# A change to a kernel

A Trainium2 kernel in raw Bass. Each change is traced through the code before it is run; then its result is given, and at the end why.

## The inputs

The reference program's inputs, by name, type and shape:

~~~text
L0_attn_hidden_states: float32 [2, 512, 512]
L0_attn_w_q: float32 [512, 4096]
L0_attn_w_k: float32 [512, 1024]
L0_attn_w_v: float32 [512, 1024]
L0_attn_w_o: float32 [4096, 512]
L0_ffn_codebook: float32 [8192, 8]
L0_ffn_idx_gate: int32 [1376, 64]
L0_ffn_idx_up: int32 [1376, 64]
L0_ffn_idx_down: int32 [512, 172]
L1_attn_qkv_w: float32 [12288, 512]
L1_attn_out_w: float32 [512, 4096]
L1_attn_gate_w: float32 [4096, 512]
L1_attn_norm_w: float32 [4096]
L1_ffn_w_gate: int32 [1376, 512]
L1_ffn_w_up: int32 [1376, 512]
L1_ffn_w_down: int32 [512, 1376]
L1_ffn_scale_gate: float32 []
L1_ffn_scale_up: float32 []
L1_ffn_scale_down: float32 []
~~~

## The kernel

This version passes the check below. Parts that the changes do not touch are left out, as marked.

~~~python
from contextlib import ExitStack
import concourse.bass as bass
from concourse import mybir
F32 = mybir.dt.float32
F32R = mybir.dt.float32r
I32 = mybir.dt.int32
BF16 = mybir.dt.bfloat16
F16 = mybir.dt.float16
AX = mybir.AxisListType
U32 = mybir.dt.uint32
ALU = mybir.AluOpType
ACT = mybir.ActivationFunctionType
P = 128
TOK = 1024
SEQ = 512
TILES = TOK // P
D = 512
KB = D // P
# ... lines 19 to 21 left out
FF = 1376
FT = (FF + P - 1) // P
FLAST = FF - (FT - 1) * P
CODE = 8
# ... lines 26 to 35 left out
S_AT = [(2, 256), (2, 0), (1, 0), (0, 0)]
# ... lines 37 to 70 left out
        if not last and s in (1, 2, 7):
# ... lines 72 to 90 left out
def build(nc, x, w_q, w_k, w_v, w_o, codebook, idx, qkv_w, out_w, gate_w, norm_w, decay,
          wf_gate, wf_up, wf_down, scales, out, wdram, phases="ABCD"):
    ctx = ExitStack()
    with ctx:
        def sb(name, shape, dt=F32):
            return ctx.enter_context(nc.sbuf_tensor(name, shape, dt))
        def sem(name):
            return ctx.enter_context(nc.semaphore(name))
# ... lines 99 to 111 left out
        codes_at = sb("codes_at", [P, 2, D // CODE], U32)
        gathered_rows = sb("gathered_rows", [P, 2, D])
# ... lines 114 to 117 left out
        banks = [ctx.enter_context(nc.psum_tensor(f"bank{i}", [P, 512], F32)) for i in range(8)]
# ... lines 119 to 142 left out
        consts_ready = sem("consts_ready")
        may_load = sem("may_load")
        x_loaded = sem("x_loaded")
        block = ctx.enter_context(nc.Block())
        engines = {k: [] for k in ("sync", "gpsimd", "scalar", "vector", "tensor")}
        def norm_stage(n, ready_waits, normalise, turn, store=None):
            stat = sem(f"stat{n}")
            dev = sem(f"dev{n}")
            rs = sem(f"rs{n}")
            normed = sem(f"normed{n}")
            turned = sem(f"turned{n}")
            hi = sem(f"x_hi_done{n}")
            lo = sem(f"x_ready{n}")
            def vector(e):
                ready_waits(e)
                if normalise:
# ... lines 159 to 166 left out
                    for i in range(TILES):
                        e.tensor_scalar(acc[:, i, :], acc[:, i, :], mean_var[:, i, 0:1], rstd[:, i:i + 1],
                                        ALU.subtract, ALU.mult).then_inc(normed, 1)
                if turn:
                    for i in range(TILES):
                        e.wait_ge(hi, i + 1)
                        at = slice(i * P, (i + 1) * P)
                        e.tensor_tensor(x_lo[:, :, at], banks[i % 2][:].rearrange("p (a b) -> p a b", a=KB),
                                        x_hi[:, :, at].bitcast(F32), ALU.subtract).then_inc(lo, 1)
            def scalar(e):
                if normalise:
                    e.wait_ge(stat, 2 * TILES)
                    e.activation(deviation[:], mean_var[:, :, 1], ACT.Sqrt, bias=eps[:]).then_inc(dev, 1)
                if turn:
                    for i in range(TILES):
                        e.wait_ge(turned, i + 1)
                        at = slice(i * P, (i + 1) * P)
                        e.activation(x_hi[:, :, at], banks[i % 2][:].rearrange("p (a b) -> p a b", a=KB),
                                     ACT.Copy).then_inc(hi, 1)
            def tensor(e):
# ... lines 187 to 191 left out
                for i in range(TILES):
                    if normalise:
                        e.wait_ge(normed, i + 1)
                    if i >= 2:
                        e.wait_ge(lo, i - 1)
# ... lines 197 to 200 left out
            def sync(e):
                if store is not None:
                    stored = sem("stored")
# ... lines 204 to 206 left out
                    e.wait_ge(stored, 16 * TILES)
# ... lines 208 to 210 left out
            engines["sync"].append(sync)
            return lo
        def start_sync(e):
            e.dma_start(acc[:], x.rearrange("(t p) d -> p t d", p=P)).then_inc(x_loaded, 16)
        const_step = sem("const_step")
        def start_gpsimd(e):
# ... lines 217 to 220 left out
            e.affine_select(out=identity[:], in_=identity[:], compare_op=ALU.not_equal, fill=1.0, base=0,
                            pattern=[[-1, P]], channel_multiplier=1).then_inc(const_step, 1)
            e.affine_select(out=mask[:, SEQ - P:SEQ], in_=mask[:, SEQ - P:SEQ], compare_op=ALU.is_ge, fill=NEG,
                            base=0, pattern=[[-1, P]], channel_multiplier=1).then_inc(const_step, 1)
            e.iota(row_number[:], pattern=[[P, HI_BLOCKS]], base=0, channel_multiplier=1,
                   allow_small_or_imprecise_dtypes=True).then_inc(const_step, 1)
            e.iota(entry_number[:], pattern=[[1, LO]], base=0, channel_multiplier=0,
                   allow_small_or_imprecise_dtypes=True).then_inc(const_step, 1)
# ... lines 229 to 234 stand in the diff
            e.matmul(out_ap, l_hi, r_hi, start=start, stop=False)
            e.matmul(out_ap, l_hi, r_lo, start=False, stop=False)
            return e.matmul(out_ap, l_lo, r_hi, start=False, stop=stop)
        if "A" in phases:
            cut_r, cut_f, close = arenas("a", 27136, 8736)
            W_SHAPE = {"k": (KB, P), "v": (KB, P), "q": (KB, GROUP * P), "o": (GROUP, D)}
            stage = {k: cut_f(*s) for k, s in W_SHAPE.items()}
# ... lines 242 to 244 left out
            v_hi, v_lo = cut_r(TILES, P), cut_r(TILES, P)
# ... lines 246 to 259 left out
            w_loaded = {k: sem(f"w{k}_loaded") for k in "kvqo"}
            w_hi_done = {k: sem(f"w{k}_hi_done") for k in "kvqo"}
            w_ready = {k: sem(f"w{k}_ready") for k in "kvqo"}
            unit_made, unit_hi, unit_out = sem("unit_made"), sem("unit_hi"), sem("unit_out")
            scores_made, masked, neg_done = sem("scores_made"), sem("masked"), sem("neg_done")
            exp_done, inv_done, probs_ready = sem("exp_done"), sem("inv_done"), sem("probs_ready")
            t_made, t_hi, t_out = sem("t_made"), sem("t_hi"), sem("t_out")
            pv_made, pv_hi, pv_out = sem("pv_made"), sem("pv_hi"), sem("pv_out")
            S_BANK, T_BANK, O_BANK, U_BANK = 0, 3, 5, 6
# ... lines 269 to 291 left out
            def a_sync(e):
                def load(k, g):
                    e.dma_start(stage[k], w_src[k](g)).then_inc(w_loaded[k], 16)
                for k in "kvqo":
                    load(k, 0)
                def body(g, first, last):
                    if last:
                        return
                    for k in "kvqo":
                        e.wait_ge(w_ready[k], g + 1)
                        load(k, g + 1)
# ... lines 303 to 305 left out
            def a_tensor(e):
                def product(kind, bank, item, waits=None):
# ... lines 308 to 335 left out
                def run(g, first, last, tail=False):
                    for item, seen, base, plan, n in where(g, first, last, tail):
                        k = item[0]
                        if cnt.kind(item) == "unit":
# ... lines 340 to 342 left out
                            if k == "K" and item[1] == 0:
                                e.wait_ge(w_ready["k"], g + 1)
                            if k == "V" and item[1] == 0:
                                e.wait_ge(w_ready["v"], g + 1)
                            if k == "Q" and item[1] == 0:
                                e.wait_ge(w_ready["q"], g + 1)
                            if k == "X":
                                e.wait_ge(unit_out, unit_number(plan, base, ("V", item[1])))
                            if k == "O" and item[1] == 0 and item[2] == 0:
                                e.wait_ge(w_ready["o"], g + 1)
# ... lines 353 to 355 left out
                            product(k, banks[U_BANK + (u - 1) % 2], item).then_inc(unit_made, 1)
                        elif k == "S":
# ... lines 358 to 360 left out
                            if not (first and s == 0):
                                e.wait_ge(masked, (g * 8 + s) * QT)
                            for q in range(QT):
                                bank, at = S_AT[q]
# ... lines 365 to 399 left out
                e.wait_ge(x0_ready, TILES)
                groups(e, run)
                run(KV_HEADS, False, False, True)
            def a_scalar(e):
                def prep(k, g):
# ... lines 405 to 414 left out
                    e.activation(w_hi[k], stage[k], ACT.Copy).then_inc(w_hi_done[k], 1)
                def run(g, first, last, tail=False):
                    for item, seen, base, plan, n in where(g, first, last, tail):
                        k = item[0]
                        if k in ("K", "Q", "X"):
                            u = base["unit"] + seen["unit"]
                            bank = banks[U_BANK + (seen["unit"] - 1) % 2]
                            e.wait_ge(unit_made, u)
                            if k == "K":
# ... lines 424 to 426 left out
                                e.activation(k_hi[:, r], bank[:], ACT.Copy).then_inc(unit_hi, 1)
                            elif k == "Q":
# ... lines 429 to 431 left out
                                e.activation(q_hi[:, s % 2, :], bank[:], ACT.Copy, scale=SCALE).then_inc(unit_hi, 1)
# ... lines 433 to 472 left out
            def a_vector(e):
                def prep(k, g):
                    e.wait_ge(w_hi_done[k], g + 1)
                    e.tensor_tensor(w_lo[k], stage[k], w_hi[k].bitcast(F32), ALU.subtract).then_inc(w_ready[k], 1)
                def run(g, first, last, tail=False):
                    n_hi = 0
                    for item, seen, base, plan, n in where(g, first, last, tail):
# ... lines 480 to 484 left out
                        elif k in ("K", "Q", "X"):
                            n_hi += 1
                            bank = banks[U_BANK + (seen["unit"] - 1) % 2]
# ... lines 488 to 501 left out
                        elif k == "O":
                            t = item[1] * 4 + item[2]
                            e.wait_ge(unit_made, base["unit"] + seen["unit"])
                            e.tensor_tensor(acc[:, t, :], acc[:, t, :], banks[U_BANK + (seen["unit"] - 1) % 2][:],
                                            ALU.add).then_inc(unit_out, 1)
                        elif k == "S":
# ... lines 508 to 513 left out
                            for q in range(QT):
                                bank, at = S_AT[q]
                                c = slice(P_AT[q], P_AT[q] + (q + 1) * P)
                                e.tensor_tensor_reduce(probs[:, s % 2, c], banks[S_BANK + bank][:, at:at + (q + 1) * P],
                                                       mask[:, SEQ - (q + 1) * P:SEQ], 1.0, NEG, ALU.add, ALU.max,
                                                       row_max[:, s % 2, q:q + 1]).then_inc(masked, 1)
                            e.wait_ge(masked, (n_s + 1) * QT)
                            e.tensor_scalar(neg_max[:, s % 2, :], row_max[:, s % 2, :], -1.0, None,
                                            ALU.mult).then_inc(neg_done, 1)
# ... lines 523 to 552 left out
                    prep(k, 0)
                groups(e, run)
                run(KV_HEADS, False, False, True)
            engines["sync"].append(a_sync)
            engines["scalar"].append(a_scalar)
            engines["vector"].append(a_vector)
            engines["tensor"].append(a_tensor)
            a_units = cnt.base(KV_HEADS, "unit") + 4
# ... lines 561 to 580 stand in the diff
                        e.wait_ge(idx_loaded[k], (t + 1) * 16)
                        if not first:
                            e.wait_ge(written[k], t * 16)
                        for c in range(N_CODES):
# ... lines 585 to 602 stand in the diff
                body(FT - 1, False, True)
            engines["gpsimd"].append(gather_gpsimd)
        def mlp(name, ready, coded):
            if coded:
                cut_r, cut_f, (cut_b, cut_h), close = arenas(name, 10240, 9600, 6200)
            else:
                cut_r, cut_f, close = arenas(name, 10240, 5120)
            g_hi, g_lo = cut_r(2, KB, P), cut_r(2, KB, P)
            u_hi, u_lo = cut_r(2, KB, P), cut_r(2, KB, P)
            d_hi, d_lo = cut_r(2, D), cut_r(2, D)
            h_hi, h_lo = cut_r(2, TOK), cut_r(2, TOK)
            stage = [cut_f(3, D), cut_f(3, D)]
            gate = cut_f(2, SEQ)
            inner = cut_f(2, SEQ)
            if coded:
                ROUND = SEQ // P
                ROUNDS = KB * (P // CODE) // ROUND
                NIDX = ROUND * ROUNDS
                book = cut_f(HI_BLOCKS, LO * CODE)
                rest = cut_f(2, HI_BLOCKS * LO * CODE)
                parts = [cut_b(HI_BLOCKS, LO * CODE) for _ in range(3)]
                row_hot = cut_b(2, HI_BLOCKS, SEQ)
                spread = cut_h(2, SEQ)
                hi_half = cut_h(NIDX)
                identity_h = cut_h(P)
                codes_d, hi_int, lo_int = (cut_f(NIDX) for _ in range(3))
                entry_hot = cut_f(NIDX, LO)
                lo_f = cut_f(NIDX)
                masked_f = cut_f(2, SEQ)
# ... lines 632 to 649 stand in the diff
            def late(n, k):
                return not isinstance(n, int) or n >= k
            def sync(e):
                def load(t, par, m):
                    rows = t * P if isinstance(t, int) else e.snap(t * P)
                    tiles2 = t * 2 if isinstance(t, int) else e.snap(t * 2)
                    now = t if isinstance(t, int) else e.snap(t)
# ... lines 657 to 663 stand in the diff
                        e.wait_ge(s["w_made"] if coded else s["w_ready"], left)
                        e.sem_inc(may_load, 1)
                    if not is_int(t, 0):
                        e.wait_ge(s["loaded"], so_far)
                    e.wait_ge(ready, 1)
# ... lines 669 to 681 stand in the diff
                                    w.rearrange("(c p) n -> p c n", p=P)[:, :, bass.ds(rows, m)]).then_inc(done, 16)
                    e.dma_start(stage[par][0:m, 2, :].bitcast(I32), wf_down[bass.ds(rows, m), :]).then_inc(done, 16)
                if not coded:
                    e.dma_start(scale_sb[:], scales.to_broadcast([P, 3])).then_inc(s["scales_loaded"], 16)
                else:
                    e.wait_ge(ready, 1)
                    e.dma_start(book, codebook.rearrange("(b p l) k -> p b (l k)", p=P, l=LO)
                                ).then_inc(pick["book_loaded"], 16)
                tiles(e, load)
            per_load = 16 if coded else 48
            def dest(k, par, lo):
                return {0: (g_hi, g_lo), 1: (u_hi, u_lo), 2: (d_hi, d_lo)}[k][lo][:, par]
# ... lines 694 to 697 left out
            def source(k, par, m):
                b = banks[T_BANK + (par + k) % 2][:] if coded else stage[par][:, k, :].bitcast(I32)
                return width(k, m, b if k == 2 else b.rearrange("p (a b) -> p a b", a=KB))
            def scale_of(k, m):
                return scale_sb[0:(m if k == 2 else P), k:k + 1]
            def next_of(t, par, m):
                if is_int(t, FT - 1):
                    return None
                return t + 1, 1 - par, P
            def tensor(e):
# ... lines 708 to 717 stand in the diff
                        src = down_rows[:, c * P:(c + 1) * P] if k == 2 else stage[par][:, k, c * P:(c + 1) * P]
                        x_ = e.transpose(banks[T_BANK + (par + k) % 2][:, c * P:(c + 1) * P], src, identity[:])
                    x_.then_inc(s["w_made"], 1)
                def gather(t, par):
                    def spread_rows(q):
                        if late(t * ROUNDS + q, 2):
                            e.wait_ge(pick["spread_copied"], t * ROUNDS + q - 1)
                        for g in range(ROUND):
                            c = q * ROUND + g
                            x_ = e.matmul(banks[U_BANK + q % 2][:, g * P:(g + 1) * P],
                                          hi_half[:, c:c + 1].to_broadcast([P, P]), identity_h, start=True, stop=True)
                        x_.then_inc(pick["spread_made"], 1)
                    def pick_rows(q):
                        e.wait_ge(pick["hot"], t * ROUNDS + q + 1)
                        if late(t * ROUNDS + q, 2):
                            e.wait_ge(pick["masked"], t * ROUNDS + q - 1)
                        for g in range(ROUND):
                            for b in range(HI_BLOCKS):
                                for n, part in enumerate(parts):
                                    x_ = e.matmul(banks[G_BANK + q % 2][:, g * P:(g + 1) * P],
                                                  row_hot[:, q % 2, b, g * P:(g + 1) * P], part[:, b, :],
                                                  start=(b == 0 and n == 0), stop=(b == HI_BLOCKS - 1 and n == 2))
                        x_.then_inc(pick["picked"], 1)
                    e.wait_ge(pick["codes_ready"], t + 1)
                    for q in range(2):
                        if not is_int(t, 0):
                            e.wait_ge(s["inner_done"], t * 2 - 1 + q)
# ... lines 745 to 748 left out
                        down_tile(t - 2, par, P, 2)
                        down_tile(t - 2, par, P, 3)
                    if not is_int(t, 0):
                        e.wait_ge(s["silu_done"], t * 2)
                    for q in range(ROUNDS):
                        pick_rows(q)
                        if q + 2 < ROUNDS:
# ... lines 756 to 767 stand in the diff
                            e.wait_ge(pick["spread_copied" if k else "masked"], (t + 1) * ROUNDS)
                        if not coded and not is_int(t, 0):
                            e.wait_ge(s[out_], t * 2 + half - 1)
                        for c in range(KB):
                            x_ = three(e, banks[bank + half][0:m, :], hi[:, par, c, 0:m], lo[:, par, c, 0:m],
                                       x_hi[:, c, r], x_lo[:, c, r], c == 0, c == KB - 1)
                        x_.then_inc(s[made], 1)
# ... lines 775 to 783 stand in the diff
                    three(e, banks[D_BANK + i % D_RING][:], h_hi[0:m, par, r], h_lo[0:m, par, r], d_hi[0:m, par, :],
                          d_lo[0:m, par, :], True, True).then_inc(s["down_made"], 1)
                def down(t, par, m):
                    for i in range(TILES):
# ... lines 788 to 793 stand in the diff
                    up(t, par, m, 1)
                    if coded and nxt:
                        gather(*nxt[0:2])
                    elif not is_int(t, 0):
                        down(t - 1, 1 - par, P)
                e.wait_ge(ready, TILES)
                if coded:
                    gather(0, 0)
                tiles(e, body)
                down(FT - 1, 0, FLAST)
            def scalar(e):
                def part(k, t, par, m):
                    if coded:
                        e.wait_ge(s["w_made"], t * 3 + k + 1)
                    elif k == 0:
                        e.wait_ge(s["loaded"], (t + 1) * per_load)
                    if not (isinstance(t, int) and t < 2):
                        if k < 2:
                            e.wait_ge(s["u_made"], (t - 1) * 2)
                        else:
                            e.wait_ge(s["down_made"], (t - 1) * TILES)
                    e.activation(width(k, m, dest(k, par, 0)), source(k, par, m), ACT.Copy,
                                 scale=1.0 if coded else scale_of(k, m)).then_inc(s["w_hi_done"], 1)
                def silu(t, par, m, half):
                    e.wait_ge(s["g_made"], t * 2 + half + 1)
                    if not is_int(t, 0):
                        e.wait_ge(s["inner_done"], t * 2 + half - 1)
                    e.activation(gate[0:m, half, :], banks[G_BANK + half][0:m, :], ACT.Silu).then_inc(s["silu_done"], 1)
                def high(t, par, m, half):
                    e.wait_ge(s["inner_done"], t * 2 + half + 1)
                    if not (isinstance(t, int) and t < 2):
                        e.wait_ge(s["down_made"], (t - 1) * TILES)
                    r = slice(half * SEQ, (half + 1) * SEQ)
                    e.activation(h_hi[0:m, par, r], inner[0:m, half, :], ACT.Copy).then_inc(s["h_hi_done"], 1)
                def spread_copies(t, rounds):
                    for q in rounds:
                        e.wait_ge(pick["spread_made"], t * ROUNDS + q + 1)
                        if late(t * ROUNDS + q, 2):
                            e.wait_ge(pick["hot"], t * ROUNDS + q - 1)
                        e.activation(spread[:, q % 2, :], banks[U_BANK + q % 2][:], ACT.Copy
                                     ).then_inc(pick["spread_copied"], 1)
# ... lines 835 to 840 stand in the diff
                    elif coded:
                        part(2, t, par, P)
                    silu(t, par, m, 1)
                    high(t, par, m, 0)
                    if nxt and coded:
                        spread_copies(nxt[0], range(2))
                    high(t, par, m, 1)
# ... lines 848 to 854 stand in the diff
                if not coded:
                    e.wait_ge(s["scales_loaded"], 16)
                else:
                    spread_copies(0, range(ROUNDS))
                for k in range(2 if coded else 3):
                    part(k, 0, 0, P)
                tiles(e, body)
            def vector(e):
                def part(k, t, par, m):
                    e.wait_ge(s["w_hi_done"], t * 3 + k + 1)
                    e.scalar_tensor_tensor(out=width(k, m, dest(k, par, 1)), in0=source(k, par, m),
                                           scalar=1.0 if coded else scale_of(k, m),
                                           in1=width(k, m, dest(k, par, 0)).bitcast(F32), op0=ALU.mult,
                                           op1=ALU.subtract).then_inc(s["w_ready"], 1)
                def mult(t, par, m, half):
                    e.wait_ge(s["silu_done"], t * 2 + half + 1)
                    e.wait_ge(s["u_made"], t * 2 + half + 1)
                    if not is_int(t, 0):
                        e.wait_ge(s["h_ready"], t * 2 + half - 1)
                    e.tensor_tensor(inner[0:m, half, :], gate[0:m, half, :], banks[U_BANK + half][0:m, :],
                                    ALU.mult).then_inc(s["inner_done"], 1)
                def low(t, par, m, half):
                    r = slice(half * SEQ, (half + 1) * SEQ)
                    e.wait_ge(s["h_hi_done"], t * 2 + half + 1)
                    e.tensor_tensor(h_lo[0:m, par, r], inner[0:m, half, :], h_hi[0:m, par, r].bitcast(F32),
                                    ALU.subtract).then_inc(s["h_ready"], 1)
                def add_tile(t, i):
                    e.wait_ge(s["down_made"], t * TILES + i + 1)
                    e.tensor_tensor(acc[:, i, :], acc[:, i, :], banks[D_BANK + i % D_RING][:],
                                    ALU.add).then_inc(s["down_out"], 1)
                def add(t):
                    for i in range(TILES):
                        add_tile(t, i)
                def split_book():
                    left = book.rearrange("p a b -> p (a b)")
                    e.wait_ge(pick["book_loaded"], 16)
                    for n in range(3):
                        flat = parts[n].rearrange("p a b -> p (a b)")
                        e.tensor_copy(flat, left).then_inc(pick["book_part"], 1)
                        e.wait_ge(pick["book_part"], 2 * n + 1)
                        if n < 2:
                            e.tensor_tensor(rest[:, n, :], left, flat, ALU.subtract).then_inc(pick["book_part"], 1)
                            e.wait_ge(pick["book_part"], 2 * n + 2)
                            left = rest[:, n, :]
                def split_codes(t):
                    e.wait_ge(pick["codes_loaded"], (t + 1) * 16)
                    if not is_int(t, 0):
                        e.wait_ge(pick["reduced"], t * ROUNDS)
                    e.tensor_scalar(hi_int.bitcast(I32), codes_d.bitcast(I32), LO.bit_length() - 1, None,
                                    ALU.logical_shift_right).then_inc(pick["codes_split"], 1)
                    e.tensor_scalar(lo_int.bitcast(I32), codes_d.bitcast(I32), LO - 1, None,
                                    ALU.bitwise_and).then_inc(pick["codes_split"], 1)
                    e.wait_ge(pick["codes_split"], t * 3 + 2)
                    e.tensor_copy(hi_half, hi_int.bitcast(I32))
                    e.tensor_copy(lo_f, lo_int.bitcast(I32)).then_inc(pick["codes_split"], 1)
                    e.wait_ge(pick["codes_split"], t * 3 + 3)
                    e.tensor_tensor(entry_hot, lo_f.unsqueeze(2).to_broadcast([P, NIDX, LO]),
                                    entry_number[:].unsqueeze(1).to_broadcast([P, NIDX, LO]), ALU.is_equal
                                    ).then_inc(pick["codes_ready"], 1)
                def gather(t, par, lows=None):
                    def hot(q):
                        e.wait_ge(pick["spread_copied"], t * ROUNDS + q + 1)
                        if late(t * ROUNDS + q, 2):
                            e.wait_ge(pick["picked"], t * ROUNDS + q - 1)
# ... lines 919 to 921 left out
                        x_.then_inc(pick["hot"], 1)
                    def take(q):
                        e.wait_ge(pick["picked"], t * ROUNDS + q + 1)
                        if late(t * ROUNDS + q, 2):
                            e.wait_ge(pick["reduced"], t * ROUNDS + q - 1)
                        e.tensor_tensor(masked_f[:, q % 2, :].rearrange("p (a b) -> p a b", b=CODE),
                                        banks[G_BANK + q % 2][:].rearrange("p (a b) -> p a b", b=CODE),
                                        entry_hot.rearrange("p a b -> p (a b)")[:, q * ROUND * LO:(q + 1) * ROUND * LO]
                                        .unsqueeze(2).to_broadcast([P, ROUND * LO, CODE]), ALU.mult
                                        ).then_inc(pick["masked"], 1)
                        e.wait_ge(pick["masked"], t * ROUNDS + q + 1)
                        w = ROUND * CODE
                        e.tensor_reduce(down_rows[:, q * w:(q + 1) * w].rearrange("p (g k) -> p g k", g=ROUND),
                                        masked_f[:, q % 2, :].rearrange("p (g l k) -> p g k l", g=ROUND, l=LO),
                                        AX.X, ALU.add).then_inc(pick["reduced"], 1)
                    for q in range(2):
                        hot(q)
                        if lows is not None:
                            lows(q)
                    for q in range(ROUNDS):
                        if late(t, 2) and q < TILES:
                            add_tile(t - 2, q)
# ... lines 944 to 955 stand in the diff
                        part(1, *nxt)
                    elif coded:
                        part(2, t, par, P)
                    mult(t, par, m, 1)
                    if nxt and coded:
                        gather(nxt[0], nxt[1], lambda half: low(t, par, m, half))
                        return
                    low(t, par, m, 0)
                    low(t, par, m, 1)
                    if not is_int(t, 0):
                        add(t - 1)
                    if nxt:
                        part(2, *nxt)
                if coded:
# ... lines 970 to 983 left out
        if "B" in phases:
            coded_out = mlp("code", x1_ready, True)
            x2_ready = norm_stage(2, lambda e: e.wait_ge(coded_out, FT * TILES), True, "C" in phases,
                                  out if "C" not in phases else None)
        if "C" in phases:
# ... lines 989 to 1009 left out
            c = {k: sem(f"c_{k}") for k in
# ... lines 1011 to 1014 left out
            c_loaded = {k: sem(f"c_w{k}_loaded") for k in LIN}
            c_hi_done = {k: sem(f"c_w{k}_hi_done") for k in LIN}
            c_ready = {k: sem(f"c_w{k}_ready") for k in LIN}
# ... lines 1018 to 1054 left out
            def c_tensor(e):
# ... lines 1056 to 1116 left out
                def body(h, first, last):
                    step(h, 0, True, h * 2, not first, not first)
                    step(h, 1, True, h * 2 + 1, True, not first)
                e.wait_ge(x2_ready, TILES)
# ... lines 1121 to 1128 left out
            def c_scalar(e):
# ... lines 1130 to 1137 left out
                def unit(k, n, b):
# ... lines 1139 to 1149 left out
                    if k in "kq":
                        hi = {"k": k_h, "q": q_h}[k][:, b, :]
# ... lines 1152 to 1154 left out
                        e.activation(hi, dst, ACT.Copy).then_inc(c["part_hi"], 1)
# ... lines 1156 to 1203 left out
                def body(h, first, last):
                    step(h, 0, h * 2, True, not first, first, last)
                    step(h, 1, h * 2 + 1, True, True, first, last)
# ... lines 1207 to 1214 left out
            def c_vector(e):
                def low(k, n, b):
                    i = "kq".index(k)
                    hi = {"k": k_h, "q": q_h}[k][:, b, :]
                    lo = {"k": k_l, "q": q_l}[k][:, b, :]
                    e.wait_ge(c["part_hi"], n * 2 + i + 1)
                    e.tensor_tensor(lo, whole[k], hi.bitcast(F32), ALU.subtract).then_inc(c["part_ready"], 1)
# ... lines 1222 to 1225 left out
                def scores_scaled(m):
                    for i, (at, w, blocks) in enumerate(S_PIECES):
# ... lines 1228 to 1230 left out
                        for j, col in blocks:
                            n = SEQ - j * P
                            e.tensor_tensor(s_f[:, at + col:at + col + n], banks[S_B + i][:, col:col + n],
                                            dec[:, 0:n], ALU.mult).then_inc(c["s_scaled"], 1)
# ... lines 1235 to 1247 left out
                def add(o, p, i):
                    e.wait_ge(c["o_made"], o * 4 + i + 1)
                    t = p * 4 + i
                    e.tensor_tensor(proj[:, t, :], proj[:, t, :], banks[O_B][:], ALU.add).then_inc(c["o_added"], 1)
# ... lines 1252 to 1274 left out
                def body(h, first, last):
                    step(h, 0, h * 2, True, not first, not first)
                    step(h, 1, h * 2 + 1, True, True, not first)
# ... lines 1278 to 1289 left out
            def c_gpsimd(e):
                def low(k, h):
                    e.wait_ge(c_hi_done[k], h + 1)
                    e.tensor_tensor(c_lo[k], c_stage[k], c_hi[k].bitcast(F32), ALU.subtract).then_inc(c_ready[k], 1)
# ... lines 1294 to 1302 left out
                def body(h, first, last):
                    if not first:
                        low("g", h)
                        square_sum(h * 2 - 1, 1)
                    decays(h)
                    if not last:
                        low("k", h + 1)
                        low("q", h + 1)
                    square_sum(h * 2, 0)
                    if not last:
                        low("v", h + 1)
                    low("o", h)
# ... lines 1315 to 1353 left out
def host_arrays(inputs):
# ... lines 1355 to 1359 left out
    down = np.pad(a["L0_idx_down"], ((0, 0), (0, pad // CODE))).reshape(KB, P, FT, P // CODE)
    idx = np.stack([tiles_of_rows(a["L0_idx_gate"]), tiles_of_rows(a["L0_idx_up"]),
# ... lines 1362 to 1378 left out
def kernel(**inputs):
# ... lines 1380 to 1386 left out
    for name in _INS:
        a = _np.ascontiguousarray(laid[name])
        arrays[f"in_{name}_dram"] = a
        args.append(nc.dram_tensor(f"in_{name}_dram", a.shape, _mybir.dt.from_np(a.dtype), kind="ExternalInput").ap())
# ... lines 1391 to 1395 left out
~~~

## The check

Each version is built for the chip and then run in the instruction-level simulator with its race detector on. The run must end, and the outputs must be finite and agree with the reference within bounds. A version can fail by a data race, a semaphore race, a deadlock, NaN or inf, wrong values, a read of memory that it has not written, or a refusal by the build. The simulator fills memory that was never written with NaN and refuses most reads of bytes that still belong to an earlier tile.

## Change 1, to the kernel above

~~~diff
--- before.py
+++ after.py
@@ -229,6 +229,15 @@
             e.wait_ge(const_step, 7)
             e.memset(stats[:, 0, 0:1], 0.0).then_inc(consts_ready, 1)
         engines["sync"].append(start_sync)
+        if "B" in phases:
+            idx_loaded = [sem(f"idx_loaded{k}") for k in range(2)]
+            def load_idx(e, k, t):
+                e.dma_start(codes_at[:, k, :].bitcast(I32), idx[bass.ts(t, 1), k, :, :].rearrange("a p c -> (a p) c")
+                            ).then_inc(idx_loaded[k], 16)
+            def first_codes(e):
+                load_idx(e, 0, 0)
+                load_idx(e, 1, 0)
+            engines["gpsimd"].append(first_codes)
         engines["gpsimd"].append(start_gpsimd)
         x0_ready = norm_stage(0, lambda e: None, False, True)
         def three(e, out_ap, l_hi, l_lo, r_hi, r_lo, start, stop):
@@ -561,20 +570,17 @@
             x1_ready = norm_stage(1, lambda e: e.wait_ge(unit_out, a_units), True, "B" in phases,
                                  out if "B" not in phases else None)
         if "B" in phases:
-            idx_loaded = [sem(f"idx_loaded{k}") for k in range(2)]
             gathered = [sem(f"gathered{k}") for k in range(2)]
             written = [sem(f"written{k}") for k in range(2)]
             N_CODES = D // CODE
             paced = sem("paced")
             def gather_gpsimd(e):
-                def load_idx(k, t):
-                    e.dma_start(codes_at[:, k, :].bitcast(I32), idx[bass.ts(t, 1), k, :, :].rearrange("a p c -> (a p) c")
-                                ).then_inc(idx_loaded[k], 16)
                 def write(k, t):
                     e.wait_ge(gathered[k], (t + 1) * 16 * N_CODES)
                     e.dma_start(wdram[bass.ts(t * 2 + k, 1), :, :].rearrange("a p c -> (a p) c"),
                                 gathered_rows[:, k, :]).then_inc(written[k], 16)
                 def body(t, first, last):
+                    m = FLAST if last else P
                     for k in range(2):
                         if not first:
                             e.wait_ge(paced, t * 2 + k)
@@ -585,18 +591,16 @@
                             if c == 0:
                                 e.tensor_tensor(pool_pace[:, k:k + 1], eps[0:1, :], eps[0:1, :],
                                                 ALU.add).then_inc(paced, 1)
-                            e.indirect_dma_start(gathered_rows[:, k, c * CODE:(c + 1) * CODE], None, codebook,
-                                                 bass.IndirectOffsetOnAxis(ap=codes_at[:, k, c:c + 1], axis=0)
+                            e.indirect_dma_start(gathered_rows[0:m, k, c * CODE:(c + 1) * CODE], None, codebook,
+                                                 bass.IndirectOffsetOnAxis(ap=codes_at[0:m, k, c:c + 1], axis=0)
                                                  ).then_inc(gathered[k], 16)
                         if k:
                             write(k - 1, t)
                             if not last:
-                                load_idx(k - 1, t + 1)
+                                load_idx(e, k - 1, t + 1)
                     write(1, t)
                     if not last:
-                        load_idx(1, t + 1)
-                for k in range(2):
-                    load_idx(k, 0)
+                        load_idx(e, 1, t + 1)
                 body(0, True, False)
                 with e.Fori(1, FT - 1) as t:
                     body(t, False, False)
@@ -632,18 +636,21 @@
                 down_rows = cut_f(D)
                 pick = {k: sem(f"pick_{k}") for k in
                         ("book_loaded", "book_part", "codes_loaded", "codes_split", "codes_ready",
-                         "spread_made", "spread_copied", "hot", "picked", "masked", "reduced")}
+                         "last_up", "spread_made", "spread_copied", "hot", "picked", "masked", "reduced")}
             close()
             G_BANK, U_BANK, D_BANK, T_BANK, D_RING = 0, 2, 4, 6, 4
             s = {k: sem(f"{name}_{k}") for k in
                  ("loaded", "g_made", "u_made", "silu_done", "inner_done", "h_hi_done", "h_ready",
                   "w_made", "w_hi_done", "w_ready", "down_made", "down_out", "scales_loaded")}
             def tiles(e, body):
+                pairs = (FT - 5) // 2 if coded else (FT - 3) // 2
                 body(0, 0, P)
                 body(1, 1, P)
-                with e.Fori(0, (FT - 3) // 2) as i:
+                with e.Fori(0, pairs) as i:
                     body(i * 2 + 2, 0, P)
                     body(i * 2 + 3, 1, P)
+                for t in range(2 * pairs + 2, FT - 1):
+                    body(t, t % 2, P)
                 body(FT - 1, 0, FLAST)
             def is_int(t, v):
                 return isinstance(t, int) and t == v
@@ -657,7 +664,7 @@
                     whole_tiles, left, so_far = (v if isinstance(t, int) else e.snap(v) for v in
                                                  ((t + 1) * 16, (t - 1) * 3, t * per_load))
                     if coded:
-                        for k in range(2):
+                        for k in range(1 if is_int(t, FT - 1) else 2):
                             e.wait_ge(written[k], whole_tiles)
                         e.sem_inc(may_load, 1)
                     if not (isinstance(t, int) and t < 2):
@@ -669,13 +676,17 @@
                     e.sem_inc(may_load, 1)
                     done = s["loaded"]
                     if coded:
-                        e.dma_start(stage[par][:, 0:2, :], wdram[bass.ds(tiles2, 2), :, :].rearrange("k p c -> p k c")
+                        n = 1 if is_int(t, FT - 1) else 2
+                        e.dma_start(stage[par][:, 0:n, :], wdram[bass.ds(tiles2, n), :, :].rearrange("k p c -> p k c")
                                     ).then_inc(done, 16)
                         if not is_int(t, 0):
                             e.wait_ge(pick["codes_ready"], now)
                             e.sem_inc(may_load, 1)
                         e.dma_start(codes_d.bitcast(I32), idx[bass.ds(now, 1), 2, :, :].rearrange("a p c -> (a p) c")
                                     ).then_inc(pick["codes_loaded"], 16)
+                        if is_int(t, FT - 1):
+                            e.wait_ge(written[1], whole_tiles)
+                            e.dma_start(stage[par][:, 1, :], wdram[tiles2 + 1, :, :]).then_inc(pick["last_up"], 16)
                         return
                     for k, w in enumerate((wf_gate, wf_up)):
                         e.dma_start(stage[par][:, k, :].rearrange("p (a b) -> p a b", a=KB)[:, :, 0:m].bitcast(I32),
@@ -708,10 +719,12 @@
                 def turn(k, t, par, m):
                     if k == 0:
                         e.wait_ge(s["loaded"], (t + 1) * per_load)
+                    if k == 1 and is_int(t, FT - 1):
+                        e.wait_ge(pick["last_up"], 16)
                     if not (isinstance(t, int) and 3 * t + k < 2):
                         e.wait_ge(s["w_ready"], t * 3 + k - 1)
                     if k < 2 and late(t, 2):
-                        e.wait_ge(s["down_out"], (t - 1) * TILES)
+                        e.wait_ge(s["down_out"], (t if is_int(t, FT - 1) else t - 1) * TILES)
                     if k == 2:
                         e.wait_ge(pick["reduced"], (t + 1) * ROUNDS)
                     for c in range(KB):
@@ -756,12 +769,16 @@
                             spread_rows(q + 2)
                         if late(t, 2) and q + 4 < TILES:
                             down_tile(t - 2, par, P, q + 4)
-                        if q >= ROUNDS - 2:
+                        if q >= ROUNDS - 2 and not is_int(t, FT - 1):
                             turn(q - (ROUNDS - 2), t, par, P)
-                def up(t, par, m, half):
+                    if is_int(t, FT - 1):
+                        down(t - 1, 1 - par, P)
+                        turn(0, t, par, P)
+                def up(t, par, m, half, matrices=(0, 1)):
                     r = slice(half * SEQ, (half + 1) * SEQ)
-                    for k, (hi, lo, bank, made, out_) in enumerate(
-                            ((g_hi, g_lo, G_BANK, "g_made", "silu_done"), (u_hi, u_lo, U_BANK, "u_made", "inner_done"))):
+                    for k in matrices:
+                        hi, lo, bank, made, out_ = ((g_hi, g_lo, G_BANK, "g_made", "silu_done"),
+                                                    (u_hi, u_lo, U_BANK, "u_made", "inner_done"))[k]
                         if half == 0:
                             e.wait_ge(s["w_ready"], t * 3 + k + 1)
                         if coded and half == 0:
@@ -775,9 +792,10 @@
                 def down_tile(t, par, m, i):
                     if i == 0:
                         e.wait_ge(s["w_ready"], t * 3 + 3)
-                        e.wait_ge(s["h_ready"], t * 2 + 2)
-                    if coded and i == T_BANK - D_BANK and not is_int(t, FT - 1):
-                        e.wait_ge(s["w_ready"], t * 3 + 6)
+                    if i == 0 or (is_int(t, FT - 1) and i == TILES // 2):
+                        e.wait_ge(s["h_ready"], t * 2 + (1 if is_int(t, FT - 1) and i == 0 else 2))
+                    if coded and i == T_BANK - D_BANK:
+                        e.wait_ge(s["w_ready"], t * 3 + (3 if isinstance(t, int) and t >= FT - 2 else 6))
                     if not (is_int(t, 0) and i < D_RING):
                         e.wait_ge(s["down_out"], t * TILES + i + 1 - D_RING)
                     r = slice(i * P, (i + 1) * P)
@@ -788,6 +806,14 @@
                         down_tile(t, par, m, i)
                 def body(t, par, m):
                     nxt = next_of(t, par, m)
+                    if coded and not nxt:
+                        up(t, par, m, 0, (0,))
+                        up(t, par, m, 1, (0,))
+                        turn(1, t, par, m)
+                        turn(2, t, par, m)
+                        up(t, par, m, 0, (1,))
+                        up(t, par, m, 1, (1,))
+                        return
                     up(t, par, m, 0)
                     if coded:
                         turn(2, t, par, m)
@@ -835,6 +861,16 @@
                 def body(t, par, m):
                     nxt = next_of(t, par, m)
                     silu(t, par, m, 0)
+                    if not nxt:
+                        if coded:
+                            silu(t, par, m, 1)
+                            part(1, t, par, P)
+                            part(2, t, par, P)
+                        high(t, par, m, 0)
+                        if not coded:
+                            silu(t, par, m, 1)
+                        high(t, par, m, 1)
+                        return
                     if nxt and not coded:
                         part(0, *nxt)
                         part(1, *nxt)
@@ -848,7 +884,8 @@
                     if nxt and coded:
                         spread_copies(nxt[0], range(2, ROUNDS))
                         part(0, *nxt)
-                        part(1, *nxt)
+                        if not is_int(nxt[0], FT - 1):
+                            part(1, *nxt)
                     elif nxt:
                         part(2, *nxt)
                 e.wait_ge(ready, 1)
@@ -944,12 +981,25 @@
                         take(q)
                         if q + 2 < ROUNDS:
                             hot(q + 2)
-                        if q >= ROUNDS - 2:
+                        if q >= ROUNDS - 2 and not is_int(t, FT - 1):
                             part(q - (ROUNDS - 2), t, par, P)
+                    if is_int(t, FT - 1):
+                        add(t - 1)
+                        part(0, t, par, P)
                 def body(t, par, m):
                     nxt = next_of(t, par, m)
                     if nxt and coded:
                         split_codes(nxt[0])
+                    if not nxt:
+                        if coded:
+                            part(1, t, par, P)
+                            part(2, t, par, P)
+                        for half in range(2):
+                            mult(t, par, m, half)
+                            low(t, par, m, half)
+                        if not coded:
+                            add(t - 1)
+                        return
                     mult(t, par, m, 0)
                     if nxt and not coded:
                         part(0, *nxt)
~~~

### Trace

1. Hunks in diff order.
 - `idx_loaded` and `load_idx` move up; `first_codes` queues both tile-0 loads of `codes_at` at the head of gpsimd.
 - In the gather, `m = FLAST if last else P` limits the indirect DMAs to 96 rows of `gathered_rows`/`codes_at` on the last tile.
 - New semaphore `last_up`; `tiles` runs fewer loop pairs for coded and unrolls the rest.
 - Sync's last load is split: gate rows first, then codes, then up rows under `last_up`.
 - `turn` gets the `last_up` wait and a larger `down_out` bound.
 - `gather(FT-1)` runs `down(t - 1, ...)` and `turn(0)` only; `up` takes `matrices`; `down_tile` has new bounds on `h_ready` and `w_ready`.
 - The last bodies of tensor, scalar and vector are reordered; vector's `add(t - 1)` moves into `gather`.

2. Constants: FF=1376, so FT=11, FLAST=96 and the last tile is 10 (par 0). ROUND=4, ROUNDS=4*16/4=16, TILES=8.
 - `tiles` coded: pairs=3, so 0, 1, loop 2..7, then range(8,10) gives 8 and 9, then 10.
 - Uncoded: pairs=4, loop 2..9, range(10,10) is empty, then 10.
 - Parities 8→0 and 9→1 agree. Tile 9 is now a Python integer, so `next_of` gives exactly 10 and every `is_int(..., FT - 1)` test fires. Closed.

3. `first_codes`: is `codes_at` still in other use, or a count changed? It is its own `sb` tensor, and `idx` is an input. Each `idx_loaded[k]` still gets 16 per tile. Later loads follow `write(k - 1, t)`, which waits for `gathered[k - 1]` in full, so the codes have been consumed.

4. 96-row gather: `write` still sends all 128 rows of `gathered_rows`. Are rows 96..127 unwritten? Tiles 0..9 wrote them, and gpsimd waited for tile 9's gathers before its write. They hold finite stale rows. After the transpose they become columns 96..127, and `up` uses `hi[:, par, c, 0:m]` with m=96. Completion still counts 16 per DMA: the Trainium skill says the full increment arrives whatever the shape.

5. Sync, tile 10: waits `written[0]`>=176, `w_made`>=27, `loaded`>=160. `stage[0]` was last read by turns 0 and 1 of tile 8, inside the first 27 turns, so both slots are free. The gate load makes `loaded` 176.
 - The codes load waits `codes_ready`>=10, as before.
 - The up load waits `written[1]`>=176, then fills `stage[par][:, 1, :]` from `wdram[21]`, both [128, 512]. `turn(1)` waits `last_up`>=16, which only this DMA raises. Its write-after-read is covered by the earlier `w_made` wait on the same engine.

6. Turn order and T banks. Turn number n=3t+k uses bank 6+(n%2). Tile 10: n=30 in bank 6, 31 in bank 7, 32 in bank 6.
 - Down tiles also use banks 6 and 7 (D_BANK=4, ring 4). In `gather(10)`: `down(8)`, then `down(9)`, then `turn(0)`, which waits `down_out`>=80, all of tiles 0..9. Turns 1 and 2 follow on the same queue.
 - `turn(2)` needs `w_ready`>=31 (part 0 left bank 6) and `reduced`>=176.
 - Turn 1 at bank 7 needs `w_ready`>=30. Bank 7's later occupant, `down(9)` i=7, was drained by the 80.

7. `down_tile` bounds. Tile 8, i=2: `t >= FT - 2` is false, so `w_ready`>=30: tile 9's turn 2 (n=29) was read. Tile 9, i=2: bound 30 again. Could it miss a turn of tile 10? None is issued yet. Tile 10, i=2: bound 33 covers n=31 and n=32. Kept at 6 the bound for tile 9 would have been 33 and circular; the change avoids that.
 - `h_ready` for tile 10: 21 at i=0, 22 at i=4. Tiles 0..3 read columns 0..511, which is half 0, and i=4 starts half 1. Closed.

8. Deadlock around `gather(10)`.
 - Tensor `down(9)` needs `w_ready`>=30 (part(2,9), earlier in vector's body(9)) and `h_ready`>=20. Vector runs `low(9, half)` in the first loop of its gather, needing scalar's `high(9)`. Those wait only for `inner_done` and `down_made`>=64, done in `gather(9)`.
 - Vector finishes 16 takes with `add_tile(8, 0..7)`, then `add(9)` waits `down_made` 73..80. Tensor issues these after its picks.
 - `turn(0)` then gets 80 and raises `w_made` to 31. Scalar's `part(0,10)`, last in body(9), proceeds, then vector's. `w_ready` becomes 31. No cycle.

9. Last body, coded.
 - Tensor: gate halves (`w_ready`>=31, `masked`>=176 free banks 0 and 1), turn 1, turn 2, up half 0 (`w_ready`>=32, `spread_copied`>=176), up half 1.
 - Scalar: `silu` 0 and 1 (`g_made` 21, 22; `inner_done` 19, 20 already met), parts 1 and 2, then `high` 0 and 1.
 - Vector: parts 1 and 2, then mult, low, mult, low.
 - Is part 1 blocked? It needs `w_made`>=32, and turn 1 precedes the up matmuls. Part 2 needs `w_made`>=33 and `down_made`>=72, both met independently. `mult(0)` needs `u_made`>=21; `high(0)` follows `inner_done`>=21; `low(0)` follows `h_hi_done`>=21; the second half repeats this. It drains.
 - Orders of increments agree across engines: w_hi 31, 32, 33 and h_hi 21, 22.
 - Part 1 overwrites `u_hi[0]` after `u_made`>=18 (tile 8 done); part 2 overwrites `d_hi[0]` after tile 8's downs.

10. `acc` read-after-write on VectorE: the skill says VectorE's pipeline flush does not make such a read safe without a semaphore. `add(9, i)` follows `down_made` of a matmul that waited `down_out`>=69+i, while `add(8, i)` is count 65+i. Ordered. For tile 10, bound 77+i covers count 73+i. Totals stay at 88 = FT*TILES for the norm.

11. Uncoded last body: scalar silu, high, silu, high; vector mult, low, mult, low, `add(9)`. Tensor issues both ups before `down(9)`; the ups wait only on `silu_done`/`inner_done` up to 20 and parts made in body(9). `down(9)` needs tile 8's adds, done in body(9), and `h_ready`>=20. No cycle, and no add is lost.

12. Vector's closing lines after `tiles` are left out; they must add tile 10 as before, and the diff does not touch them. One more semaphore is added; the full count cannot be formed here. No buffer grows.

13. The riskiest new access is `turn(0, 10)` into bank 6 just after `down(9)`; the raised bound `down_out`>=80 with `add(t - 1)` in vector's gather closes it. The late up rows are closed by `last_up`. Every place traced is ordered and live, so the forecast is a pass.

Verdict before the run: it passes the check (chance of passing: 85 in 100).

### Result

The version passed the check.

## Why change 1 passed

A near version failed with a data race:

~~~text
RaceCondition: Single-core race (core 0)
READ(plain_code) without proper synchronization with prior op WRITE(plain_code) that updates pick_last_up to 16, but this READ only waited on pick_last_up >= 0. The prior op is SDMA packets on HWDGE queue of SP (qSPDynamicHW) engines 0,1,2,3,4,5,6,7,8,9,10,11,12,13,14,15 (#56 on engine 0).
Prior Instruction I-202 :  SP DMACopy wait:S[written1]>=176 out=[dt.float32@plain_code_set+512:[[9600, 128], [1, 512]]] in=[dt.float32@coded_weights_dram_set+1376256:[[512, 128], [1, 512]]] queue=qSPDynamicHW mode=Copy oob_is_err=True cce_op=AluOpType.bypass single_packet=False ant_dge_precooked=True  update:S[pick_last_up]+=16
[cut]
~~~

From that version to this one:

~~~diff
--- before.py
+++ after.py
@@ -644,9 +644,12 @@
                   "w_made", "w_hi_done", "w_ready", "down_made", "down_out", "scales_loaded")}
             def tiles(e, body):
+                pairs = (FT - 5) // 2 if coded else (FT - 3) // 2
                 body(0, 0, P)
                 body(1, 1, P)
-                with e.Fori(0, (FT - 3) // 2) as i:
+                with e.Fori(0, pairs) as i:
                     body(i * 2 + 2, 0, P)
                     body(i * 2 + 3, 1, P)
+                for t in range(2 * pairs + 2, FT - 1):
+                    body(t, t % 2, P)
                 body(FT - 1, 0, FLAST)
             def is_int(t, v):
@@ -793,5 +796,5 @@
                         e.wait_ge(s["h_ready"], t * 2 + (1 if is_int(t, FT - 1) and i == 0 else 2))
                     if coded and i == T_BANK - D_BANK:
-                        e.wait_ge(s["w_ready"], min(t * 3 + 6, FT * 3) if isinstance(t, int) else t * 3 + 6)
+                        e.wait_ge(s["w_ready"], t * 3 + (3 if isinstance(t, int) and t >= FT - 2 else 6))
                     if not (is_int(t, 0) and i < D_RING):
                         e.wait_ge(s["down_out"], t * TILES + i + 1 - D_RING)
~~~

The place most likely to break is the split load of the last tile. Sync calls `load` with the integer `FT - 1`, so it fetches the up rows in a separate DMA that raises `last_up`. On the tensor engine only `if k == 1 and is_int(t, FT - 1): e.wait_ge(pick["last_up"], 16)` guards the read, and `is_int` is false for a loop register.

In the near version, tiles 8 and 9 were the last trip of `Fori(0, (FT - 3) // 2)`. `next_of` therefore passed a register for tile 10 to `gather`. The test failed there, and the ordinary branch issued `turn(1)` without the wait. The message fits: the write at `plain_code_set+512` is the second 512-column block of `stage[0]`, its source offset 1376256 is `wdram` row 21, and the read "only waited on pick_last_up >= 0". The printed part of the message does not name the reading instruction; in the printed code of the coded branch, only the transpose in `turn` reads that block.

With `pairs = (FT - 5) // 2`, tile 9 is a Python integer, so `gather` receives the integer 10. `turn(1)` leaves `gather` and waits in the last body.

The `w_ready` hunk goes with this. The old `min(t * 3 + 6, FT * 3)` would ask 33 for tile 9, ahead of tile 10's turns on the same queue; that mix was not run. The rule, from the code and the message: the reader must be ordered after the DMA that writes, here by a wait on its semaphore `last_up`.

The trace in hindsight. The forecast was right. Step 2 decided it: an integer tile 9 makes every `is_int(..., FT - 1)` test fire; step 5 tied `turn(1)` to `last_up`. Step 7 rightly found that 33 would be circular for tile 9 and that 30 suffices.

Step 1 is false in "`turn(0)` only": `gather(FT-1)` also runs `spread_rows`, `pick_rows` and `down_tile(t - 2, ...)`, as step 6 itself uses. The other counts recheck: 176, 27, 80, 30, 69+i against 65+i.

Step 12 rested on left-out lines (vector's close after `tiles`) and an unformed semaphore total; the result settles both for the build and simulator. Step 13 named `turn(0)` as the riskiest access, while the near run failed on the `last_up` DMA's rows.

To carry over. Where a special last iteration is chosen by a Python test such as `is_int`, check that every engine reaches that iteration with an integer, including through a look-ahead call from the preceding iteration inside a hardware loop.
